# Causal attention and quantized gated FFN, each with residual and layernorm

A Trainium2 kernel in Tile, and a series of changes to it. Each change is traced through the code, then its result is given.

The kernel runs 32 passes, one per pair of heads (4 batches of 8 pairs), and `SLOT` fixes the order in which each pass traces its units. `s_unit` finds row maxima, `max_unit` writes them as extra contraction rows of the query tile, `st_unit` forms transposed probabilities, `av_unit` accumulates values and `end_unit` normalises. Projections after the first six, the output projection and FFN are closures in `fill`, which `filler` runs between the steps of a pass and `need` runs on demand. Most matrices are split into high and low float32r parts and multiplied on the Tensor engine, while the Vector, Scalar and GpSimd engines evacuate, exponentiate and split. Tile slots per tag, together with dependencies that follow the code order, order the engines, and q, k, v, the FFN weights and the first layernorm's output are also stored in DRAM tiles.

## The reference

~~~python
import numpy as np
import jax
import jax.numpy as jnp
def _softmax(x, axis=-1):
    return jax.nn.softmax(x, axis=axis)
def _gelu(x):
    return jax.nn.gelu(x, approximate=True)
def _silu(x):
    return jax.nn.silu(x)
def _sigmoid(x):
    return jax.nn.sigmoid(x)
def _layernorm(x, axis=-1, eps=1e-05):
    m = jnp.mean(x, axis=axis, keepdims=True)
    v = jnp.var(x, axis=axis, keepdims=True)
    return (x - m) / jnp.sqrt(v + eps)
def _scatter_add(tgt, idx, src, axis=0):
    return tgt.at[idx].add(src)
def _segment_sum(src, seg, n):
    return jax.ops.segment_sum(src, seg, n)
kernel_name = 'mk_seq_postln_d1_jaxref_r4_b56138'
def setup_inputs(seed: int=0):
    np.random.seed(seed)
    _w = jnp.asarray
    def _L0_attn_setup():
        import jax, jax.numpy as jnp
        import numpy as np
        import math
        D_MODEL = 512
        NUM_HEADS = 16
        HEAD_DIM = D_MODEL // NUM_HEADS
        key = jax.random.key(seed)
        k_x, k_wqkv, k_bqkv, k_wo, k_bo = jax.random.split(key, 5)
        B, S = (2, 512)
        scale = 1.0 / math.sqrt(D_MODEL)
        return {'x': jax.random.normal(k_x, (B, S, D_MODEL), dtype=jnp.float32), 'w_qkv': jax.random.normal(k_wqkv, (3 * D_MODEL, D_MODEL), dtype=jnp.float32) * scale, 'b_qkv': jax.random.normal(k_bqkv, (3 * D_MODEL,), dtype=jnp.float32) * 0.01, 'w_out': jax.random.normal(k_wo, (D_MODEL, D_MODEL), dtype=jnp.float32) * scale, 'b_out': jax.random.normal(k_bo, (D_MODEL,), dtype=jnp.float32) * 0.01}
    _L0_attn_in = _L0_attn_setup()
    def _L0_ffn_setup():
        import jax, jax.numpy as jnp
        import numpy as np
        ZERO_POINT = 128.0
        def _dequant(wq, scale):
            return (wq.astype(jnp.float32) - ZERO_POINT) * scale[:, None]
        key = jax.random.key(seed)
        ks = jax.random.split(key, 7)
        H, I = (512, 2048)
        B, S = (2, 512)
        hidden_state = jax.random.normal(ks[0], (B, S, H), dtype=jnp.float32)
        gate_w = jax.random.randint(ks[1], (I, H), 0, 64, dtype=jnp.int32)
        up_w = jax.random.randint(ks[2], (I, H), 0, 64, dtype=jnp.int32)
        down_w = jax.random.randint(ks[3], (H, I), 0, 64, dtype=jnp.int32)
        gate_scale = jax.random.uniform(ks[4], (I,), dtype=jnp.float32) * 0.02
        up_scale = jax.random.uniform(ks[5], (I,), dtype=jnp.float32) * 0.02
        down_scale = jax.random.uniform(ks[6], (H,), dtype=jnp.float32) * 0.02
        return {'hidden_state': hidden_state, 'gate_w': gate_w, 'gate_scale': gate_scale, 'up_w': up_w, 'up_scale': up_scale, 'down_w': down_w, 'down_scale': down_scale}
    _L0_ffn_in = _L0_ffn_setup()
    _d = {'L0_attn_x': _L0_attn_in['x'], 'L0_attn_w_qkv': _L0_attn_in['w_qkv'], 'L0_attn_b_qkv': _L0_attn_in['b_qkv'], 'L0_attn_w_out': _L0_attn_in['w_out'], 'L0_attn_b_out': _L0_attn_in['b_out'], 'L0_ffn_gate_w': _L0_ffn_in['gate_w'], 'L0_ffn_gate_scale': _L0_ffn_in['gate_scale'], 'L0_ffn_up_w': _L0_ffn_in['up_w'], 'L0_ffn_up_scale': _L0_ffn_in['up_scale'], 'L0_ffn_down_w': _L0_ffn_in['down_w'], 'L0_ffn_down_scale': _L0_ffn_in['down_scale']}
    _x0 = _d['L0_attn_x']
    _d['L0_attn_x'] = jax.random.normal(jax.random.fold_in(jax.random.key(seed), 1), (4, 512, 512), dtype=_x0.dtype)
    del _x0
    return _d
def reference(L0_attn_x, L0_attn_w_qkv, L0_attn_b_qkv, L0_attn_w_out, L0_attn_b_out, L0_ffn_gate_w, L0_ffn_gate_scale, L0_ffn_up_w, L0_ffn_up_scale, L0_ffn_down_w, L0_ffn_down_scale):
    def _L0_attn_ref(x, w_qkv, b_qkv, w_out, b_out):
        import jax, jax.numpy as jnp
        import numpy as np
        import math
        D_MODEL = 512
        NUM_HEADS = 16
        HEAD_DIM = D_MODEL // NUM_HEADS
        B, S, D = x.shape
        H, Hd = (NUM_HEADS, HEAD_DIM)
        qkv = jnp.einsum('bsd,ed->bse', x, w_qkv) + b_qkv
        qkv = qkv.reshape(B, S, 3, H, Hd)
        q = jnp.transpose(qkv[:, :, 0], (0, 2, 1, 3))
        k = jnp.transpose(qkv[:, :, 1], (0, 2, 1, 3))
        v = jnp.transpose(qkv[:, :, 2], (0, 2, 1, 3))
        scores = jnp.einsum('bhqd,bhkd->bhqk', q, k) / math.sqrt(Hd)
        causal = jnp.triu(jnp.full((S, S), -jnp.inf, dtype=scores.dtype), k=1)
        scores = scores + causal[None, None]
        attn = jax.nn.softmax(scores, axis=-1)
        out = jnp.einsum('bhqk,bhkd->bhqd', attn, v)
        out = jnp.transpose(out, (0, 2, 1, 3)).reshape(B, S, D)
        return jnp.einsum('bsd,ed->bse', out, w_out) + b_out
    def _L0_ffn_ref(hidden_state, gate_w, gate_scale, up_w, up_scale, down_w, down_scale):
        import jax, jax.numpy as jnp
        import numpy as np
        ZERO_POINT = 128.0
        def _dequant(wq, scale):
            return (wq.astype(jnp.float32) - ZERO_POINT) * scale[:, None]
        Wg = _dequant(gate_w, gate_scale)
        Wu = _dequant(up_w, up_scale)
        Wd = _dequant(down_w, down_scale)
        g = jnp.einsum('bsh,ih->bsi', hidden_state, Wg)
        u = jnp.einsum('bsh,ih->bsi', hidden_state, Wu)
        h = jax.nn.silu(g) * u
        return jnp.einsum('bsi,hi->bsh', h, Wd)
    x = L0_attn_x
    x = _layernorm(x + _L0_attn_ref(x, L0_attn_w_qkv, L0_attn_b_qkv, L0_attn_w_out, L0_attn_b_out), axis=-1)
    x = _layernorm(x + _L0_ffn_ref(x, L0_ffn_gate_w, L0_ffn_gate_scale, L0_ffn_up_w, L0_ffn_up_scale, L0_ffn_down_w, L0_ffn_down_scale), axis=-1)
    return x
_drawn_inputs = setup_inputs
def setup_inputs(seed=0):
    import zlib
    import numpy as np
    out = dict(_drawn_inputs(seed))
    spreads = {}
    factors = {}
    for name, (base, spread) in spreads.items():
        noise = np.random.default_rng([zlib.crc32(name.encode()), seed]).standard_normal(out[name].shape)
        drawn = base * np.exp(spread * noise) if base else spread * noise
        out[name] = jnp.asarray(drawn.astype(out[name].dtype))
    for name, factor in factors.items():
        out[name] = (out[name] * factor).astype(out[name].dtype)
    return out
~~~

## The kernel

This version passes the check below.

~~~python
import math
from contextlib import ExitStack
import concourse.bass as bass
import concourse.tile as tile
from concourse import mybir
from concourse.bass import ts
from concourse.masks import make_identity
from concourse._compat import with_exitstack
F32 = mybir.dt.float32
F32R = mybir.dt.float32r
I32 = mybir.dt.int32
AF = mybir.ActivationFunctionType
ALU = mybir.AluOpType
AX = mybir.AxisListType
PSUM = bass.MemoryType.PSUM
EPS = 1e-5
ZERO_POINT = 128.0
MASKED = -3.0e38
HI, LO = 0, 1
NBA, NBF = 5, 3
NKT = 3
TLS = True
NQ = 2
NU = 69
GROUP = 4
PREFETCH = 6
BACKLOG = 12.0
CENG = "d"
SLOT = "Q T0 | S0 S1 a3 V | e T1 | S2 | T2 A0 | S3 A1 | T3 M | A2"
PHI = ("act", "act", "act", "act")
PLO = ("pool", "pool", "pool", "pool")
@with_exitstack
def tile_attention_ffn_postln(
    ctx: ExitStack,
    tc: tile.TileContext,
    x: bass.AP,
    xT: bass.AP,
    w_qkT: bass.AP,
    w_vT: bass.AP,
    b_qk: bass.AP,
    b_v: bass.AP,
    w_outT: bass.AP,
    b_out: bass.AP,
    gate_wT: bass.AP,
    gate_s: bass.AP,
    up_wT: bass.AP,
    up_s: bass.AP,
    down_wT: bass.AP,
    down_s: bass.AP,
    out: bass.AP,
):
    nc = tc.nc
    P = 128
    B, D, S = xT.shape
    FF = gate_wT.shape[1]
    HD = 32
    NDC = D // P
    NFC = FF // P
    NT = S // P
    NP = D // (2 * HD)
    NPAIR = B * NP
    QSCALE = 1.0 / math.sqrt(HD)
    HALF = P // 2
    DR = bass.MemoryType.DRAM
    const = ctx.enter_context(tc.tile_pool(name="const", bufs=1))
    small = ctx.enter_context(tc.tile_pool(name="small", bufs=4))
    work = ctx.enter_context(tc.tile_pool(name="work", bufs=2))
    ps = ctx.enter_context(tc.tile_pool(name="ps", bufs=1, space=PSUM))
    dram = ctx.enter_context(tc.tile_pool(name="dram", bufs=1, space=DR))
    def bank(name, fill=False):
        return ps.tile([P, S], F32, tag="f" if fill else "a", name=name, bufs=NBF if fill else NBA)
    def u(name, dt=F32R):
        return work.tile([P, S], dt, tag="u", name=name, bufs=NU)
    ident = const.tile([P, P], F32, name="ident")
    make_identity(nc, ident)
    ident_r = const.tile([P, P], F32R, name="ident_r")
    nc.vector.tensor_copy(ident_r, ident)
    mask = const.tile([P, S], F32, name="mask")
    nc.gpsimd.memset(mask, 0.0)
    nc.gpsimd.affine_select(
        out=mask[:, S - P :], in_=mask[:, S - P :], compare_op=ALU.is_ge, fill=MASKED, base=0,
        pattern=[[-1, P]], channel_multiplier=1,
    )
    eps = const.tile([P, 1], F32, name="eps")
    nc.gpsimd.memset(eps, EPS)
    neghalf = const.tile([P, 1], F32, name="neghalf")
    nc.gpsimd.memset(neghalf, -0.5)
    q_dram = dram.tile([B, NDC, 3 * P, S], F32, name="q_dram")
    k_dram = dram.tile([B, NDC, 3 * P, S], F32, name="k_dram")
    v_dram = dram.tile([B, NT * 2, P, D], F32, name="v_dram")
    w_dram = dram.tile([3 * NFC, P, S], F32, name="w_dram")
    x1_dram = dram.tile([B * S, D], F32, name="x1_dram")
    bqk_sb = const.tile([P, 2 * NDC], F32, name="bqk_sb")
    bv_sb = const.tile([P, D], F32, name="bv_sb")
    bo_sb = const.tile([P, D], F32, name="bo_sb")
    ds_sb = const.tile([P, D], F32, name="ds_sb")
    gs_sb = const.tile([P, NFC], F32, name="gs_sb")
    us_sb = const.tile([P, NFC], F32, name="us_sb")
    gh_sb = const.tile([P, NFC], F32, name="gh_sb")
    gu_sb = const.tile([P, NFC], F32, name="gu_sb")
    def to_hi(eng, hi, src):
        if eng == "pool":
            nc.gpsimd.tensor_scalar(hi, src, 1.0, 1.0, ALU.mult, ALU.mult)
        elif eng == "dve":
            nc.vector.tensor_copy(hi, src)
        else:
            nc.scalar.copy(hi, src)
    def to_lo(eng, lo, src, hi):
        e = nc.gpsimd if eng == "pool" else nc.vector
        e.tensor_tensor(lo, src, hi.bitcast(F32), ALU.subtract)
    def split(name, src, hi_eng, lo_eng):
        hi, lo = u(f"{name}_hi"), u(f"{name}_lo")
        to_hi(hi_eng, hi, src)
        to_lo(lo_eng, lo, src, hi)
        return hi, lo
    PAIRS = ((HI, HI), (HI, LO), (LO, HI))
    ws, xs, done = {}, {}, set()
    def load_w(t, c, src, engs):
        s = u(f"ws_{t}_{c}", F32)
        nc.sync.dma_start(s, src)
        ws[t, c] = split(f"w_{t}_{c}", s, *engs)
    def load_x(b, c, engs):
        s = u(f"xs_{b}_{c}", F32)
        nc.sync.dma_start(s, xT[b, ts(c, P), :])
        xs[b, c] = split(f"x_{b}_{c}", s, *engs)
    def qk_unit(b, t, hg):
        a = bank(f"qk_{b}_{t}_{hg}", True)
        n = 0
        for c in range(NDC):
            for hw, hx in PAIRS:
                nc.tensor.matmul(
                    a, ws[t, c][hw][:, ts(hg, P)], xs[b, c][hx],
                    start=(n == 0), stop=(n == 3 * NDC - 1),
                )
                n += 1
        hi, lo = u(f"qkh_{b}_{t}_{hg}"), u(f"qkl_{b}_{t}_{hg}")
        bias = bqk_sb[:, t * NDC + hg : t * NDC + hg + 1]
        nc.scalar.activation(hi, a, AF.Identity, bias=bias)
        nc.vector.scalar_tensor_tensor(lo, a, bias, hi.bitcast(F32), ALU.add, ALU.subtract)
        done.add(("qk", b, t, hg))
        dst = (q_dram, k_dram)[t][b, hg].rearrange("(i p) s -> p i s", p=P)
        twice = hi.bitcast(F32).unsqueeze(1).to_broadcast([P, 2, S])
        if t == 0:
            nc.sync.dma_start(dst[:, 0::2, :], twice)
            nc.sync.dma_start(dst[:, 1, :], lo.bitcast(F32))
        else:
            nc.sync.dma_start(dst[:, 0:2, :], twice)
            nc.sync.dma_start(dst[:, 2, :], lo.bitcast(F32))
    def v_unit(b, tt):
        a = bank(f"v_{b}_{tt}", True)
        n = 0
        for c in range(NDC):
            for hx, hw in PAIRS:
                nc.tensor.matmul(
                    a, xs[b, c][hx][:, ts(tt, P)], ws[2, c][hw],
                    start=(n == 0), stop=(n == 3 * NDC - 1),
                )
                n += 1
        v = u(f"v_{b}_{tt}", F32)
        nc.vector.tensor_tensor(v, a, bv_sb, ALU.add)
        for l, part in enumerate(split(f"v_{b}_{tt}", v, "act", "pool")):
            nc.sync.dma_start(v_dram[b, 2 * tt + l], part.bitcast(F32))
        done.add(("v", b, tt))
    k_tiles, v_tiles = [], []
    for i in range(NKT):
        k_tiles.append(const.tile([P, 2, S], F32R, name=f"kstack{i}"))
    for i in range(2):
        vt = const.tile([P, 2, 2 * NT, HALF], F32R, name=f"vpair{i}")
        nc.gpsimd.memset(vt.bitcast(F32), 0.0)
        v_tiles.append(vt)
    sel = work.tile([P, 2, S], F32, tag="p", name="sel")
    nc.gpsimd.memset(sel[96:100], 0.0)
    for r in (0, 2):
        nc.gpsimd.affine_select(
            out=sel[96:100], in_=sel[96:100], compare_op=ALU.not_equal, fill=1.0, base=-r,
            pattern=[[-1, 2], [0, S]], channel_multiplier=1,
        )
    for kt in k_tiles:
        nc.gpsimd.tensor_scalar(kt[96:100], sel[96:100], 1.0, 1.0, ALU.mult, ALU.mult)
    spread_f = const.tile([8, 4, HD], F32, name="spread_f")
    nc.gpsimd.memset(spread_f, 0.0)
    for r in (0, 4):
        nc.gpsimd.affine_select(
            out=spread_f, in_=spread_f, compare_op=ALU.not_equal, fill=1.0, base=-r,
            pattern=[[-1, 4], [0, HD]], channel_multiplier=1,
        )
    spread = const.tile([8, 4, HD], F32R, name="spread")
    nc.gpsimd.tensor_scalar(spread, spread_f, 1.0, 1.0, ALU.mult, ALU.mult)
    qst, kst, vst = {}, {}, {}
    def load_qk(t):
        b, hp = divmod(t, NP)
        need({("qk", b, i, hp // 2) for i in (0, 1)})
        hg, r0 = hp // 2, (hp % 2) * 2
        q = work.tile([P, 2, S], F32R, tag="qstack", name=f"qst_{t}", bufs=NQ)
        k = k_tiles[t % NKT]
        for dst, src in ((q, q_dram), (k, k_dram)):
            nc.sync.dma_start(
                dst[0:96].bitcast(F32),
                src[b, hg].rearrange("(r h) s -> r h s", h=4)[:, r0 : r0 + 2, :],
            )
        qst[t], kst[t] = q, k
    def load_v(t):
        b, hp = divmod(t, NP)
        need({("v", b, tt) for tt in range(NT)})
        v = v_tiles[t % 2]
        for j in range(2):
            h = 2 * hp + j
            nc.sync.dma_start(
                v[:, j].bitcast(F32)[:, :, j * HD : (j + 1) * HD],
                v_dram[b, :, :, h * HD : (h + 1) * HD].rearrange("c p d -> p c d"),
            )
        vst[t] = v
    mx, tot, rt = {}, {}, {}
    def s_unit(t, qt):
        n = (qt + 1) * P
        if qt == 0:
            mx[t] = small.tile([P, NT, 2], F32, tag="mx", name=f"mx_{t}")
            tot[t] = small.tile([P, NT, 2], F32, tag="tot", name=f"tot_{t}")
        if qt < 2:
            a = bank(f"sc_{t}_{qt}")
            sc = [a[:, j * n : (j + 1) * n] for j in range(2)]
        else:
            sc = [bank(f"sc_{t}_{qt}_{j}")[:, :n] for j in range(2)]
        for j in range(2):
            nc.tensor.matmul(
                sc[j], qst[t][0:96, j, ts(qt, P)], kst[t][0:96, j, :n], start=True, stop=True
            )
        for j in range(2):
            nc.vector.tensor_tensor_reduce(
                sc[j], sc[j], mask[:, S - n :], 1.0, MASKED, ALU.add, ALU.max,
                mx[t][:, qt, j : j + 1],
            )
        nms = small.tile([P, 2], F32, tag="nms", name=f"nms_{t}_{qt}")
        nc.vector.tensor_scalar(nms, mx[t][:, qt, :], -QSCALE, None, ALU.mult)
        for j in range(2):
            nc.scalar.activation(
                sc[j], sc[j], AF.Exp, bias=nms[:, j : j + 1], scale=QSCALE,
                accum_out=tot[t][:, qt, j : j + 1],
            )
    def rows(name, hl, k):
        a = bank(name)
        for qt in range(NT):
            nc.tensor.transpose(a[0:k, ts(qt, P)].bitcast(F32R), hl[:, qt], ident_r)
        return a
    def max_unit(t):
        hl = small.tile([P, NT, 2, 2], F32R, tag="mhl", name=f"mhl_{t}")
        nc.vector.tensor_scalar(hl[:, :, HI, :], mx[t], -1.0, None, ALU.mult)
        nc.vector.scalar_tensor_tensor(
            hl[:, :, LO, :], mx[t], -1.0, hl[:, :, HI, :].bitcast(F32), ALU.mult, ALU.subtract
        )
        a = rows(f"mrow_{t}", hl.rearrange("p t l j -> p t (l j)"), 4)
        for j in range(2):
            nc.scalar.copy(qst[t][96:100, j, :], a[0:4, :])
    pT, avs = {}, {}
    def st_unit(t, kc):
        n = S - kc * P
        if kc >= 2:
            a = bank(f"st_{t}_{kc}")
            st = [a[:, j * n : (j + 1) * n] for j in range(2)]
        else:
            st = [bank(f"st_{t}_{kc}_{j}")[:, :n] for j in range(2)]
        p = work.tile([P, 2, S], F32, tag="p", name=f"p_{t}_{kc}")[:, :, :n]
        for j in range(2):
            nc.tensor.matmul(
                st[j], kst[t][0:100, j, ts(kc, P)], qst[t][0:100, j, kc * P :],
                start=True, stop=True,
            )
        if kc >= 2:
            nc.scalar.activation(
                p, a[:, : 2 * n].rearrange("p (j n) -> p j n", j=2), AF.Exp, scale=QSCALE
            )
        else:
            for j in range(2):
                nc.scalar.activation(p[:, j, :], st[j], AF.Exp, scale=QSCALE)
        nc.gpsimd.affine_select(
            out=p[:, :, :P], in_=p[:, :, :P], compare_op=ALU.is_ge, fill=0.0, base=0,
            pattern=[[0, 2], [1, P]], channel_multiplier=-1,
        )
        hl = work.tile([P, 2, 2, n], F32R, tag=f"pT{kc}", name=f"pT_{t}_{kc}", bufs=1)
        to_hi(PHI[kc], hl[:, HI], p)
        to_lo(PLO[kc], hl[:, LO], p, hl[:, HI])
        pT[t, kc] = hl
    def av_unit(t, kc):
        if kc == 0:
            avs[t] = bank(f"av_{t}")
        hl = pT.pop((t, kc))
        for j in range(2):
            for l in (HI, LO):
                nc.tensor.matmul(
                    avs[t][:, kc * P :], vst[t][:, j, 2 * kc : 2 * kc + 2, :].rearrange("p l d -> p (l d)"), hl[:, l, j, :],
                    start=(kc == j == l == 0), stop=(kc == NT - 1 and j == l == 1),
                )
    oT, oT_f = {}, {}
    def end_unit(t):
        b, hp = divmod(t, NP)
        hg, odd = hp // 2, hp % 2
        a = avs.pop(t)
        low = u(f"vlow_{t}", F32)
        nc.scalar.copy(low[0:HALF], a[HALF:P, :])
        if not odd:
            oT_f[b, hg] = u(f"oTf_{b}_{hg}", F32)
            rt[b, hg] = small.tile([P, NT, 4], F32, tag="rt", name=f"rt_{b}_{hg}")
        o = oT_f[b, hg]
        nc.vector.tensor_tensor(
            o[odd * HALF : (odd + 1) * HALF], a[0:HALF, :], low[0:HALF], ALU.add
        )
        r = rt[b, hg]
        nc.vector.reciprocal(r[:, :, 2 * odd : 2 * odd + 2], tot[t])
        if odd:
            hl = small.tile([P, NT, 2, 4], F32R, tag="rhl", name=f"rhl_{b}_{hg}")
            nc.vector.tensor_copy(hl[:, :, HI, :], r)
            nc.vector.tensor_tensor(
                hl[:, :, LO, :], r, hl[:, :, HI, :].bitcast(F32), ALU.subtract
            )
            a = rows(f"rrow_{t}", hl.rearrange("p t l j -> p t (l j)"), 8)
            r8 = u(f"r8_{t}")
            nc.scalar.copy(r8[0:8], a[0:8, :])
            nc.tensor.matmul(
                a, spread.rearrange("r h d -> r (h d)"), r8[0:8], start=True, stop=True
            )
            nc.vector.tensor_tensor(o, a, o, ALU.mult)
            oT[b, hg] = split(f"oT_{b}_{hg}", o, "pool", "pool")
    def layernorm(tag, dst, src):
        st = small.tile([P, 6], F32, tag="st", name=f"st_{tag}")
        nc.vector.bn_stats(st, src)
        mv = small.tile([P, 2], F32, tag="mv", name=f"mv_{tag}")
        nc.vector.bn_aggr(mv, st)
        var = small.tile([P, 1], F32, tag="var", name=f"var_{tag}")
        nc.gpsimd.tensor_tensor(var, mv[:, 1:2], eps, ALU.add)
        rstd = small.tile([P, 1], F32, tag="rstd", name=f"rstd_{tag}")
        nc.gpsimd.tensor_tensor(rstd, var, neghalf, ALU.pow)
        nc.vector.tensor_scalar(dst, src, mv[:, 0:1], rstd, ALU.subtract, ALU.mult)
    X1 = {}
    def out_unit(b, tt):
        t = u(f"xres_{b}_{tt}", F32)
        nc.sync.dma_start(t, x[ts(b * NT + tt, P), :])
        nc.gpsimd.tensor_tensor(t, t, bo_sb, ALU.add)
        a = bank(f"op_{b}_{tt}", True)
        n = 0
        for c in range(NDC):
            for ho, hw in PAIRS:
                nc.tensor.matmul(
                    a, oT[b, c][ho][:, ts(tt, P)], ws[3, c][hw],
                    start=(n == 0), stop=(n == 3 * NDC - 1),
                )
                n += 1
        nc.vector.tensor_tensor(t, a, t, ALU.add)
        layernorm(f"a{b}_{tt}", t, t)
        nc.sync.dma_start(x1_dram[ts(b * NT + tt, P), :], t)
        X1[b, tt] = t
    def w_source(i):
        kind, fc = divmod(i, NFC)
        if kind == 2:
            return down_wT[ts(fc, P), :]
        return (gate_wT, up_wT)[kind][:, ts(fc, P)].rearrange("(c p) n -> p c n", p=P)
    def load_wf(b, i):
        w = u(f"w_{b}_{i}")
        if b > 0:
            nc.sync.dma_start(w.bitcast(F32), w_dram[i])
            return w
        s = u(f"wi_{i}", I32)
        nc.sync.dma_start(s if i >= 2 * NFC else s.rearrange("p (c n) -> p c n", n=P), w_source(i))
        if CENG[i % len(CENG)] == "d":
            nc.vector.tensor_scalar(w, s, -ZERO_POINT, None, ALU.add)
        else:
            nc.gpsimd.tensor_scalar(w, s, -ZERO_POINT, 1.0, ALU.add, ALU.mult)
        nc.sync.dma_start(w_dram[i], w.bitcast(F32))
        return w
    NG = NFC // GROUP
    w_order = []
    for g in range(NG):
        for fc in range(g * GROUP, (g + 1) * GROUP):
            w_order += [fc, NFC + fc]
        w_order += [2 * NFC + fc for fc in range(g * GROUP, (g + 1) * GROUP)]
    w_stream = [(b, i) for b in range(B) for i in w_order]
    wf = {}
    w_pos = [0]
    def prefetch(b, i):
        upto = b * len(w_order) + w_order.index(i) + PREFETCH
        while w_pos[0] < min(upto + 1, len(w_stream)):
            bb, ii = w_stream[w_pos[0]]
            wf[bb, ii] = load_wf(bb, ii)
            w_pos[0] += 1
    x1T = {}
    def x1T_unit(b, c):
        a = bank(f"tx_{b}_{c}", True)
        for tt in range(NT):
            nc.tensor.transpose(a[:, ts(tt, P)], X1[b, tt][:, ts(c, P)], ident)
        hi, lo = u(f"x1h_{b}_{c}"), u(f"x1l_{b}_{c}")
        nc.scalar.copy(hi, a)
        to_lo("dve", lo, a, hi)
        x1T[b, c] = hi, lo
    gate_ps, hs = {}, {}
    def gate_unit(b, fc, up):
        i = fc + (NFC if up else 0)
        prefetch(b, i)
        a = bank(f"gu_{b}_{i}", True)
        w = wf.pop((b, i))
        n = 0
        for c in range(NDC):
            for l in (HI, LO):
                nc.tensor.matmul(
                    a, w[:, ts(c, P)], x1T[b, c][l], start=(n == 0), stop=(n == 2 * NDC - 1)
                )
                n += 1
        if not up:
            th = u(f"th_{b}_{fc}", F32)
            nc.scalar.activation(th, a, AF.Tanh, scale=gh_sb[:, fc : fc + 1])
            nc.vector.scalar_tensor_tensor(th, th, 1.0, a, ALU.add, ALU.mult)
            gate_ps[b, fc] = th
        else:
            h = u(f"h_{b}_{fc}", F32)
            nc.vector.scalar_tensor_tensor(
                h, a, gu_sb[:, fc : fc + 1], gate_ps.pop((b, fc)), ALU.mult, ALU.mult
            )
            hs[b, fc] = split(f"h_{b}_{fc}", h, "act", "pool")
    ys = {}
    def down_unit(b, g, tt):
        fcs = range(g * GROUP, (g + 1) * GROUP)
        for fc in fcs:
            prefetch(b, 2 * NFC + fc)
        a = bank(f"dn_{b}_{g}_{tt}", True)
        n = 0
        for fc in fcs:
            for l in (HI, LO):
                nc.tensor.matmul(
                    a, hs[b, fc][l][:, ts(tt, P)], wf[b, 2 * NFC + fc],
                    start=(n == 0), stop=(n == 2 * GROUP - 1),
                )
                n += 1
        if g == 0:
            y = u(f"y_{b}_{tt}", F32)
            nc.scalar.copy(y, a)
            ys[b, tt] = y
            return
        y = ys[b, tt]
        nc.vector.tensor_tensor(y, a, y, ALU.add)
        if g == NG - 1:
            nc.gpsimd.tensor_tensor(y, y, ds_sb, ALU.mult)
            nc.gpsimd.tensor_tensor(y, y, X1[b, tt], ALU.add)
            layernorm(f"f{b}_{tt}", y, y)
            nc.sync.dma_start(out[ts(b * NT + tt, P), :], y)
    def ffn_units(b):
        units = [(0.5, lambda c=c: x1T_unit(b, c)) for c in range(NDC)]
        for g in range(NG):
            for fc in range(g * GROUP, (g + 1) * GROUP):
                units += [(1.73, lambda fc=fc, up=up: gate_unit(b, fc, up)) for up in (0, 1)]
            units += [(0.43 * GROUP, lambda g=g, tt=tt: down_unit(b, g, tt)) for tt in range(NT)]
        return units
    for c in range(NDC):
        load_w(0, c, w_qkT[ts(c, P), 0:D], ("act", "dve"))
        load_x(0, c, ("dve", "pool"))
    nc.sync.dma_start(bqk_sb, b_qk)
    for c in range(NDC):
        load_w(1, c, w_qkT[ts(c, P), D : 2 * D], ("act", "dve"))
    for c in range(NDC):
        load_w(2, c, w_vT[ts(c, P), :], ("act", "dve"))
    nc.sync.dma_start(bv_sb, b_v.partition_broadcast(P))
    def late_loads():
        nc.sync.dma_start(bo_sb, b_out.partition_broadcast(P))
        nc.sync.dma_start(ds_sb, down_s.partition_broadcast(P))
        nc.sync.dma_start(gs_sb, gate_s)
        nc.sync.dma_start(us_sb, up_s)
        nc.vector.tensor_scalar(gh_sb, gs_sb, 0.5, None, ALU.mult)
        nc.vector.tensor_tensor(gu_sb, gh_sb, us_sb, ALU.mult)
        for c in range(NDC):
            load_w(3, c, w_outT[ts(c, P), :], ("act", "pool"))
    def qk_units(b, hgs):
        return [(2.6, lambda t=t, hg=hg: qk_unit(b, t, hg)) for hg in hgs for t in range(2)]
    def v_units(b):
        return [(2.6, lambda tt=tt: v_unit(b, tt)) for tt in range(NT)]
    fill = []
    def filler(us):
        while fill and us > 0:
            w, f = fill.pop(0)
            f()
            us -= w
    def need(units):
        while units - done:
            fill.pop(0)[1]()
    for _, f in qk_units(0, [0]) + v_units(0):
        f()
    fill += qk_units(0, [1, 2, 3])
    for b in range(1, B):
        fill.append((0, lambda b=b: [load_x(b, c, ("act", "pool")) for c in range(NDC)]))
        fill += qk_units(b, [0]) + v_units(b) + qk_units(b, [1, 2, 3])
    late_loads()
    load_qk(0)
    load_v(0)
    load_qk(1)
    for qt in range(NT):
        s_unit(0, qt)
    max_unit(0)
    NSUB = len(SLOT.split("|"))
    def end(t):
        end_unit(t)
        b, hp = divmod(t, NP)
        if hp == NP - 1:
            fill[0:0] = [(2.6, lambda tt=tt: out_unit(b, tt)) for tt in range(NT)]
            fill.extend(ffn_units(b))
    for t in range(NPAIR):
        b, hp = divmod(t, NP)
        nxt = t + 1 < NPAIR
        for i, ops in enumerate(SLOT.split("|")):
            for op in ops.split():
                k = op[0]
                n = int(op[1]) if len(op) > 1 else 0
                if k == "S" and nxt:
                    s_unit(t + 1, n)
                elif k == "M" and nxt:
                    max_unit(t + 1)
                elif k == "T":
                    st_unit(t, n)
                elif k == "A":
                    av_unit(t, n)
                elif k == "E":
                    end(t)
                elif k == "a" and t > 0:
                    av_unit(t - 1, n)
                elif k == "e" and t > 0:
                    end(t - 1)
                elif k == "Q" and t + 2 < NPAIR:
                    load_qk(t + 2)
                elif k == "V" and nxt:
                    load_v(t + 1)
            left = 0 if b == 0 else BACKLOG
            steps = (NP - hp) * NSUB - i
            filler(max(0, sum(w for w, _ in fill) - left) / steps)
    for op in SLOT.replace("|", " ").split():
        if op[0] == "a":
            av_unit(NPAIR - 1, int(op[1]))
        elif op[0] == "e":
            end(NPAIR - 1)
    for _, f in fill:
        f()
def kernel(**inputs):
    import numpy as np
    import concourse.bacc as bacc
    from concourse.bass_utils import run_bass_kernel_spmd
    a = {k: np.asarray(v) for k, v in inputs.items()}
    x = a["L0_attn_x"]
    B, S, D = x.shape
    FF = a["L0_ffn_gate_w"].shape[0]
    w_qkv, b_qkv = a["L0_attn_w_qkv"], a["L0_attn_b_qkv"]
    def by_dim(v):
        v = v[: 2 * D].reshape(2 * D // 128, 4, 32, -1)
        return v.transpose(0, 2, 1, 3).reshape(2 * D, -1)
    laid = {
        "x": x.reshape(B * S, D),
        "xT": x.transpose(0, 2, 1),
        "w_qkT": by_dim(w_qkv).T,
        "w_vT": w_qkv[2 * D :].T,
        "b_qk": by_dim(b_qkv).reshape(2 * D // 128, 128).T,
        "b_v": b_qkv[2 * D :].reshape(1, D),
        "w_outT": a["L0_attn_w_out"].T,
        "b_out": a["L0_attn_b_out"].reshape(1, D),
        "gate_wT": a["L0_ffn_gate_w"].T,
        "gate_s": a["L0_ffn_gate_scale"].reshape(FF // 128, 128).T,
        "up_wT": a["L0_ffn_up_w"].T,
        "up_s": a["L0_ffn_up_scale"].reshape(FF // 128, 128).T,
        "down_wT": a["L0_ffn_down_w"].T,
        "down_s": a["L0_ffn_down_scale"].reshape(1, D),
    }
    nc = bacc.Bacc("TRN2", target_bir_lowering=False, num_devices=1)
    arrays, args = {}, []
    for name, v in laid.items():
        v = np.ascontiguousarray(v)
        arrays[f"in_{name}_dram"] = v
        args.append(
            nc.dram_tensor(
                f"in_{name}_dram", v.shape, mybir.dt.from_np(v.dtype), kind="ExternalInput"
            ).ap()
        )
    args.append(nc.dram_tensor("out_0_dram", (B * S, D), F32, kind="ExternalOutput").ap())
    with tile.TileContext(nc, schedule_with_timeline_sim=TLS) as tc:
        tile_attention_ffn_postln(tc, *args)
    r = run_bass_kernel_spmd(nc, [arrays], core_ids=[0])
    return r.results[0]["out_0_dram"].reshape(B, S, D)
~~~

## The check

Each version is built for the chip and then run in the instruction-level simulator with its race detector on. The run must end, and the outputs must be finite and agree with the reference within bounds. A version can fail by a data race (a PSUM bank conflict among them), a semaphore race, a deadlock, NaN or inf, wrong values, a read of memory that it has not written, or a refusal by the build. The simulator fills memory that was never written with NaN and refuses most reads of bytes that still belong to an earlier tile. Tile gives a tile its slot at its first write; tiles of one tag take their slots in the order in which the code first writes them, while other ready work may be reordered; a deadlock over slots is found when the kernel is built.

## Change 1, to the kernel above

~~~diff
--- before.py
+++ after.py
@@ -26,9 +26,9 @@
 PREFETCH = 6
 BACKLOG = 12.0
 CENG = "d"
-SLOT = "Q T0 | S0 S1 a3 V | e T1 | S2 | T2 A0 | S3 A1 | T3 M | A2"
-PHI = ("act", "act", "act", "act")
-PLO = ("pool", "pool", "pool", "pool")
+SLOT = "Q T0 | S0 S1 a3 V | e T1 | S2 | T2 A0 | T3 S3 M | A1 A2"
+PHI = ("dve", "dve", "dve", "dve")
+PLO = ("pool", "dve", "pool", "dve")
 @with_exitstack
 def tile_attention_ffn_postln(
     ctx: ExitStack,
~~~

The change reorders `SLOT` so that `S3` and `M` follow `T3` and `A1` moves to the last step with `A2`, and moves the `PHI` and part of the `PLO` work to the Vector engine. Two things are to be checked: whether the five "a" banks and single-buffered `pT` tags can always be released in the new order, and whether `max_unit` still follows every `s_unit` and precedes `st_unit` of its pair.

In code order each unit reads its own score banks before the next unit takes any: `s_unit` and `st_unit` take one or two, `rows` takes one. Only `avs[t]` outlives its unit. It is taken at `A0` and read out at `e` of the next pass, which stands before that pass's `A0`. So at most 1 + 2 = 3 of `NBA` = 5 banks are open at any first write. `A0`, `A1` and `A2` read `pT0` to `pT2` before `T0`, `T1` and `T2` of the next pass write them again; `a3` in step two reads `pT3` before `T3` in step six. Every release precedes the next writer.

`S0 S1`, `S2` and `S3` for pair t + 1 stand in steps two, four and six, and `M` closes step six. `T0` of that pair comes in the next pass, so `qst[t + 1][96:100]` is filled before any `st_unit` reads it. `PHI` now selects `nc.vector.tensor_copy`, and `PLO` selects `nc.vector.tensor_tensor` for kc 1 and 3; they form the same high part and remainder.

Verdict: it passes the check.

Result: the version passed the check.

## Change 2, on top of change 1

~~~diff
--- before.py
+++ after.py
@@ -21,7 +21,7 @@
 NKT = 3
 TLS = True
 NQ = 2
-NU = 69
+NU = 62
 GROUP = 4
 PREFETCH = 6
 BACKLOG = 12.0
@@ -114,7 +114,7 @@
         to_lo(lo_eng, lo, src, hi)
         return hi, lo
     PAIRS = ((HI, HI), (HI, LO), (LO, HI))
-    ws, xs, done = {}, {}, set()
+    ws, xs, done, st_done, av_done = {}, {}, set(), set(), set()
     def load_w(t, c, src, engs):
         s = u(f"ws_{t}_{c}", F32)
         nc.sync.dma_start(s, src)
@@ -190,6 +190,7 @@
     def load_qk(t):
         b, hp = divmod(t, NP)
         need({("qk", b, i, hp // 2) for i in (0, 1)})
+        assert t < NKT or (t - NKT, NT - 1) in st_done
         hg, r0 = hp // 2, (hp % 2) * 2
         q = work.tile([P, 2, S], F32R, tag="qstack", name=f"qst_{t}", bufs=NQ)
         k = k_tiles[t % NKT]
@@ -202,6 +203,7 @@
     def load_v(t):
         b, hp = divmod(t, NP)
         need({("v", b, tt) for tt in range(NT)})
+        assert t < 2 or (t - 2, NT - 1) in av_done
         v = v_tiles[t % 2]
         for j in range(2):
             h = 2 * hp + j
@@ -213,6 +215,7 @@
     mx, tot, rt = {}, {}, {}
     def s_unit(t, qt):
         n = (qt + 1) * P
+        st_done.add((t, "S", sum((t, "S", i) in st_done for i in range(1, NT + 1)) + 1))
         if qt == 0:
             mx[t] = small.tile([P, NT, 2], F32, tag="mx", name=f"mx_{t}")
             tot[t] = small.tile([P, NT, 2], F32, tag="tot", name=f"tot_{t}")
@@ -243,6 +246,8 @@
             nc.tensor.transpose(a[0:k, ts(qt, P)].bitcast(F32R), hl[:, qt], ident_r)
         return a
     def max_unit(t):
+        assert (t, "S", NT) in st_done
+        st_done.add((t, "M"))
         hl = small.tile([P, NT, 2, 2], F32R, tag="mhl", name=f"mhl_{t}")
         nc.vector.tensor_scalar(hl[:, :, HI, :], mx[t], -1.0, None, ALU.mult)
         nc.vector.scalar_tensor_tensor(
@@ -254,6 +259,7 @@
     pT, avs = {}, {}
     def st_unit(t, kc):
         n = S - kc * P
+        assert (t, "M") in st_done
         if kc >= 2:
             a = bank(f"st_{t}_{kc}")
             st = [a[:, j * n : (j + 1) * n] for j in range(2)]
@@ -280,10 +286,13 @@
         to_hi(PHI[kc], hl[:, HI], p)
         to_lo(PLO[kc], hl[:, LO], p, hl[:, HI])
         pT[t, kc] = hl
+        st_done.add((t, kc))
     def av_unit(t, kc):
         if kc == 0:
             avs[t] = bank(f"av_{t}")
         hl = pT.pop((t, kc))
+        av_done.add((t, kc))
+        assert kc < NT - 1 or all((t, i) in av_done for i in range(NT))
         for j in range(2):
             for l in (HI, LO):
                 nc.tensor.matmul(
@@ -294,6 +303,7 @@
     def end_unit(t):
         b, hp = divmod(t, NP)
         hg, odd = hp // 2, hp % 2
+        assert (t, NT - 1) in av_done
         a = avs.pop(t)
         low = u(f"vlow_{t}", F32)
         nc.scalar.copy(low[0:HALF], a[HALF:P, :])
~~~

The change lowers `NU` from 69 to 62 and adds the sets `st_done` and `av_done` with assertions on the order of units while the kernel is traced. Two things are to be checked: whether 62 slots of tag "u" suffice for the tiles that must be live together, and whether every assertion holds for the order that `SLOT` and the code around its loop produce.

In code order the "u" tiles live in batch 0 are 32 from `ws`, 8 from `xs`, at most 6 from `oT`, 3 in a `v_unit`, one `oTf` and one `vlow`: 51. The last step of pass 7 has `steps` = 1 and drains `fill`, so all projections end before `end(7)` adds FFN work. From then on there are 8 of `ws[3]`, 8 `oT`, 8 `X1` of two batches, 8 `x1T`, 10 weights (four down plus `PREFETCH`), 8 `hs`, 4 `y`. That is 54, and with one `oTf`, one `vlow` or `r8`, one `wi`, a `th` and an `h` it is 59, under 62.

`load_qk(t + 2)` in pass t asks for `(t - 1, 3)`, which `T3` added one pass earlier. `load_v(t + 1)` asks for `a3` of pair t - 1, which stands before `V`. `M` follows four `s_unit` calls, which number themselves 1 to 4. `T0` follows the previous pass's `M`, `a3` follows `A0` to `A2`, and `e` follows `a3`, also after the loop. Pairs 0 to 2 pass by `t < NKT`, and pairs 0 and 1 by `t < 2`.

Verdict: it passes the check.

Result: the version passed the check.

## Change 3, on top of change 2

~~~diff
--- before.py
+++ after.py
@@ -21,11 +21,12 @@
 NKT = 3
 TLS = True
 NQ = 2
-NU = 62
+NU = 58
 GROUP = 4
 PREFETCH = 6
 BACKLOG = 12.0
 CENG = "d"
+TAGS = {"th": 4, "low": 2, "oTf": 2, "wi": 3, "w": 14}
 SLOT = "Q T0 | S0 S1 a3 V | e T1 | S2 | T2 A0 | T3 S3 M | A1 A2"
 PHI = ("dve", "dve", "dve", "dve")
 PLO = ("pool", "dve", "pool", "dve")
@@ -69,8 +70,9 @@
     dram = ctx.enter_context(tc.tile_pool(name="dram", bufs=1, space=DR))
     def bank(name, fill=False):
         return ps.tile([P, S], F32, tag="f" if fill else "a", name=name, bufs=NBF if fill else NBA)
-    def u(name, dt=F32R):
-        return work.tile([P, S], dt, tag="u", name=name, bufs=NU)
+    def u(name, dt=F32R, tag="u"):
+        n = NU if tag == "u" else TAGS[tag]
+        return work.tile([P, S], dt, tag=tag, name=name, bufs=n)
     ident = const.tile([P, P], F32, name="ident")
     make_identity(nc, ident)
     ident_r = const.tile([P, P], F32R, name="ident_r")
@@ -305,10 +307,10 @@
         hg, odd = hp // 2, hp % 2
         assert (t, NT - 1) in av_done
         a = avs.pop(t)
-        low = u(f"vlow_{t}", F32)
+        low = u(f"vlow_{t}", F32, "low")
         nc.scalar.copy(low[0:HALF], a[HALF:P, :])
         if not odd:
-            oT_f[b, hg] = u(f"oTf_{b}_{hg}", F32)
+            oT_f[b, hg] = u(f"oTf_{b}_{hg}", F32, "oTf")
             rt[b, hg] = small.tile([P, NT, 4], F32, tag="rt", name=f"rt_{b}_{hg}")
         o = oT_f[b, hg]
         nc.vector.tensor_tensor(
@@ -323,7 +325,7 @@
                 hl[:, :, LO, :], r, hl[:, :, HI, :].bitcast(F32), ALU.subtract
             )
             a = rows(f"rrow_{t}", hl.rearrange("p t l j -> p t (l j)"), 8)
-            r8 = u(f"r8_{t}")
+            r8 = u(f"r8_{t}", F32R, "low")
             nc.scalar.copy(r8[0:8], a[0:8, :])
             nc.tensor.matmul(
                 a, spread.rearrange("r h d -> r (h d)"), r8[0:8], start=True, stop=True
@@ -364,11 +366,11 @@
             return down_wT[ts(fc, P), :]
         return (gate_wT, up_wT)[kind][:, ts(fc, P)].rearrange("(c p) n -> p c n", p=P)
     def load_wf(b, i):
-        w = u(f"w_{b}_{i}")
+        w = u(f"w_{b}_{i}", F32R, "w")
         if b > 0:
             nc.sync.dma_start(w.bitcast(F32), w_dram[i])
             return w
-        s = u(f"wi_{i}", I32)
+        s = u(f"wi_{i}", I32, "wi")
         nc.sync.dma_start(s if i >= 2 * NFC else s.rearrange("p (c n) -> p c n", n=P), w_source(i))
         if CENG[i % len(CENG)] == "d":
             nc.vector.tensor_scalar(w, s, -ZERO_POINT, None, ALU.add)
@@ -414,12 +416,12 @@
                 )
                 n += 1
         if not up:
-            th = u(f"th_{b}_{fc}", F32)
+            th = u(f"th_{b}_{fc}", F32, "th")
             nc.scalar.activation(th, a, AF.Tanh, scale=gh_sb[:, fc : fc + 1])
             nc.vector.scalar_tensor_tensor(th, th, 1.0, a, ALU.add, ALU.mult)
             gate_ps[b, fc] = th
         else:
-            h = u(f"h_{b}_{fc}", F32)
+            h = u(f"h_{b}_{fc}", F32, "th")
             nc.vector.scalar_tensor_tensor(
                 h, a, gu_sb[:, fc : fc + 1], gate_ps.pop((b, fc)), ALU.mult, ALU.mult
             )
@@ -480,11 +482,13 @@
     def v_units(b):
         return [(2.6, lambda tt=tt: v_unit(b, tt)) for tt in range(NT)]
     fill = []
+    credit = [0.0]
     def filler(us):
-        while fill and us > 0:
+        credit[0] += us
+        while fill and credit[0] > 0:
             w, f = fill.pop(0)
             f()
-            us -= w
+            credit[0] -= w
     def need(units):
         while units - done:
             fill.pop(0)[1]()
@@ -535,7 +539,7 @@
                     load_v(t + 1)
             left = 0 if b == 0 else BACKLOG
             steps = (NP - hp) * NSUB - i
-            filler(max(0, sum(w for w, _ in fill) - left) / steps)
+            filler((max(0, sum(w for w, _ in fill) - left) - credit[0]) / steps)
     for op in SLOT.replace("|", " ").split():
         if op[0] == "a":
             av_unit(NPAIR - 1, int(op[1]))
~~~

The change gives `th`/`h`, `vlow`/`r8`, `oTf`, `wi` and the 14-buffer `w` tiles their own tags, sets `NU` to 58, and makes `filler` carry a credit. Two things are to be checked: whether 14 "w" slots cover a group's `down_unit` weights together with `PREFETCH`, and whether the slots of "u" and all `TAGS` entries fit in SBUF with the other pools.

A group in `w_order` has eight gate and up weights followed by four down weights, and `prefetch` loads `PREFETCH` = 6 positions beyond the one asked for. During `down_unit` four down weights are being read and six of the next group are loaded, so 10 of the 14 "w" slots are in use. During `gate_unit` it is 7. The count covers the lifetimes.

A [P, S] tile of a four-byte type takes 2 KiB per partition. "u" has 58 slots and `TAGS` adds 4 + 2 + 2 + 3 + 14 = 25, so 83 slots take 166 KiB. `p` takes 8 KiB, `qstack` 8 KiB, and `pT0` to `pT3` take 8 + 6 + 4 + 2 = 20 KiB. The `work` pool asks for 202 KiB.

`const` already holds 12 KiB of k tiles, 8 KiB of v tiles, 8 KiB in `mask`, `bv_sb`, `bo_sb` and `ds_sb`, and 2 KiB in the identity and spread tiles: 30 KiB. The Trainium skill ("SBUF — State Buffer") gives about 208 KiB usable of 224 KiB per partition. 202 + 30 = 232 KiB exceeds both, so `work` cannot be placed.

Verdict: the build refuses it.

Result: the version was refused by the build.

~~~text
ValueError: Not enough space for pool "work" with 202 kb per partition, max_allocated=0 in MemoryType.SB. There was 175.625 kb per partition left
  Pool allocated at kernel.py:68
  line 590, in kernel: tile_attention_ffn_postln(tc, *args)
~~~

## Change 4, on top of change 2

~~~diff
--- before.py
+++ after.py
@@ -21,11 +21,12 @@
 NKT = 3
 TLS = True
 NQ = 2
-NU = 62
+NU = 58
 GROUP = 4
 PREFETCH = 6
 BACKLOG = 12.0
 CENG = "d"
+TAGS = {"th": 4, "low": 2, "oTf": 2, "wi": 3, "w": 14}
 SLOT = "Q T0 | S0 S1 a3 V | e T1 | S2 | T2 A0 | T3 S3 M | A1 A2"
 PHI = ("dve", "dve", "dve", "dve")
 PLO = ("pool", "dve", "pool", "dve")
@@ -69,8 +70,9 @@
     dram = ctx.enter_context(tc.tile_pool(name="dram", bufs=1, space=DR))
     def bank(name, fill=False):
         return ps.tile([P, S], F32, tag="f" if fill else "a", name=name, bufs=NBF if fill else NBA)
-    def u(name, dt=F32R):
-        return work.tile([P, S], dt, tag="u", name=name, bufs=NU)
+    def u(name, dt=F32R, tag="u"):
+        n = NU if tag == "u" else TAGS[tag]
+        return work.tile([P, S], dt, tag=tag, name=name, bufs=n)
     ident = const.tile([P, P], F32, name="ident")
     make_identity(nc, ident)
     ident_r = const.tile([P, P], F32R, name="ident_r")
@@ -305,10 +307,10 @@
         hg, odd = hp // 2, hp % 2
         assert (t, NT - 1) in av_done
         a = avs.pop(t)
-        low = u(f"vlow_{t}", F32)
+        low = u(f"vlow_{t}", F32, "low")
         nc.scalar.copy(low[0:HALF], a[HALF:P, :])
         if not odd:
-            oT_f[b, hg] = u(f"oTf_{b}_{hg}", F32)
+            oT_f[b, hg] = u(f"oTf_{b}_{hg}", F32, "oTf")
             rt[b, hg] = small.tile([P, NT, 4], F32, tag="rt", name=f"rt_{b}_{hg}")
         o = oT_f[b, hg]
         nc.vector.tensor_tensor(
@@ -323,7 +325,7 @@
                 hl[:, :, LO, :], r, hl[:, :, HI, :].bitcast(F32), ALU.subtract
             )
             a = rows(f"rrow_{t}", hl.rearrange("p t l j -> p t (l j)"), 8)
-            r8 = u(f"r8_{t}")
+            r8 = u(f"r8_{t}", F32R, "low")
             nc.scalar.copy(r8[0:8], a[0:8, :])
             nc.tensor.matmul(
                 a, spread.rearrange("r h d -> r (h d)"), r8[0:8], start=True, stop=True
@@ -368,7 +370,7 @@
         if b > 0:
             nc.sync.dma_start(w.bitcast(F32), w_dram[i])
             return w
-        s = u(f"wi_{i}", I32)
+        s = u(f"wi_{i}", I32, "wi")
         nc.sync.dma_start(s if i >= 2 * NFC else s.rearrange("p (c n) -> p c n", n=P), w_source(i))
         if CENG[i % len(CENG)] == "d":
             nc.vector.tensor_scalar(w, s, -ZERO_POINT, None, ALU.add)
@@ -414,12 +416,12 @@
                 )
                 n += 1
         if not up:
-            th = u(f"th_{b}_{fc}", F32)
+            th = u(f"th_{b}_{fc}", F32, "th")
             nc.scalar.activation(th, a, AF.Tanh, scale=gh_sb[:, fc : fc + 1])
             nc.vector.scalar_tensor_tensor(th, th, 1.0, a, ALU.add, ALU.mult)
             gate_ps[b, fc] = th
         else:
-            h = u(f"h_{b}_{fc}", F32)
+            h = u(f"h_{b}_{fc}", F32, "th")
             nc.vector.scalar_tensor_tensor(
                 h, a, gu_sb[:, fc : fc + 1], gate_ps.pop((b, fc)), ALU.mult, ALU.mult
             )
@@ -480,11 +482,13 @@
     def v_units(b):
         return [(2.6, lambda tt=tt: v_unit(b, tt)) for tt in range(NT)]
     fill = []
+    credit = [0.0]
     def filler(us):
-        while fill and us > 0:
+        credit[0] += us
+        while fill and credit[0] > 0:
             w, f = fill.pop(0)
             f()
-            us -= w
+            credit[0] -= w
     def need(units):
         while units - done:
             fill.pop(0)[1]()
@@ -535,7 +539,7 @@
                     load_v(t + 1)
             left = 0 if b == 0 else BACKLOG
             steps = (NP - hp) * NSUB - i
-            filler(max(0, sum(w for w, _ in fill) - left) / steps)
+            filler((max(0, sum(w for w, _ in fill) - left) - credit[0]) / steps)
     for op in SLOT.replace("|", " ").split():
         if op[0] == "a":
             av_unit(NPAIR - 1, int(op[1]))
~~~

The change gives `th`/`h`, `vlow`/`r8`, `oTf` and `wi` their own tags, lists an entry "w" in `TAGS` while `load_wf` keeps `w` in "u", lowers `NU` to 58, and adds a filler credit. Two things are to be checked: whether 58 "u" slots hold the live tiles, `w` included, and whether the tags actually used fit in SBUF with enough buffers each.

`load_wf` still calls `u(f"w_{b}_{i}")`, so weights stay in "u". During `down_unit` they number four in use plus six prefetched, 10. With them stand 8 `ws[3]`, 8 `oT`, 8 `X1` of two batches, 8 `x1T`, 8 `hs` and 4 `y`: 54 of 58. In batch 0 the count is 32 `ws`, 8 `xs`, at most 6 `oT` and 3 in a `v_unit`: 49. These two sets do not meet, because pass 7's last step has `steps` = 1, raises `credit[0]` to the whole sum and empties `fill` before `end(7)` adds FFN units.

No tile is created with tag "w"; the entry is only a dictionary value and reserves nothing. The tags used have 4 + 2 + 2 + 3 = 11 slots, and with 58 that makes 69 slots of 2 KiB, the size the printed kernel has with `NU = 69`. In code order `th` and `h` need two of 4 slots, `vlow` and `r8` follow each other and need one of 2, `oTf` needs one of 2 and ends at its `split`, and `wi` needs one of 3.

Verdict: it passes the check.

Result: the version passed the check.

## Change 5, on top of change 2

~~~diff
--- before.py
+++ after.py
@@ -21,11 +21,12 @@
 NKT = 3
 TLS = True
 NQ = 2
-NU = 62
+NU = 44
 GROUP = 4
 PREFETCH = 6
 BACKLOG = 12.0
 CENG = "d"
+TAGS = {"th": 4, "low": 2, "oTf": 2, "wi": 3}
 SLOT = "Q T0 | S0 S1 a3 V | e T1 | S2 | T2 A0 | T3 S3 M | A1 A2"
 PHI = ("dve", "dve", "dve", "dve")
 PLO = ("pool", "dve", "pool", "dve")
@@ -69,8 +70,9 @@
     dram = ctx.enter_context(tc.tile_pool(name="dram", bufs=1, space=DR))
     def bank(name, fill=False):
         return ps.tile([P, S], F32, tag="f" if fill else "a", name=name, bufs=NBF if fill else NBA)
-    def u(name, dt=F32R):
-        return work.tile([P, S], dt, tag="u", name=name, bufs=NU)
+    def u(name, dt=F32R, tag="u"):
+        n = NU if tag == "u" else TAGS[tag]
+        return work.tile([P, S], dt, tag=tag, name=name, bufs=n)
     ident = const.tile([P, P], F32, name="ident")
     make_identity(nc, ident)
     ident_r = const.tile([P, P], F32R, name="ident_r")
@@ -305,10 +307,10 @@
         hg, odd = hp // 2, hp % 2
         assert (t, NT - 1) in av_done
         a = avs.pop(t)
-        low = u(f"vlow_{t}", F32)
+        low = u(f"vlow_{t}", F32, "low")
         nc.scalar.copy(low[0:HALF], a[HALF:P, :])
         if not odd:
-            oT_f[b, hg] = u(f"oTf_{b}_{hg}", F32)
+            oT_f[b, hg] = u(f"oTf_{b}_{hg}", F32, "oTf")
             rt[b, hg] = small.tile([P, NT, 4], F32, tag="rt", name=f"rt_{b}_{hg}")
         o = oT_f[b, hg]
         nc.vector.tensor_tensor(
@@ -323,7 +325,7 @@
                 hl[:, :, LO, :], r, hl[:, :, HI, :].bitcast(F32), ALU.subtract
             )
             a = rows(f"rrow_{t}", hl.rearrange("p t l j -> p t (l j)"), 8)
-            r8 = u(f"r8_{t}")
+            r8 = u(f"r8_{t}", F32R, "low")
             nc.scalar.copy(r8[0:8], a[0:8, :])
             nc.tensor.matmul(
                 a, spread.rearrange("r h d -> r (h d)"), r8[0:8], start=True, stop=True
@@ -368,7 +370,7 @@
         if b > 0:
             nc.sync.dma_start(w.bitcast(F32), w_dram[i])
             return w
-        s = u(f"wi_{i}", I32)
+        s = u(f"wi_{i}", I32, "wi")
         nc.sync.dma_start(s if i >= 2 * NFC else s.rearrange("p (c n) -> p c n", n=P), w_source(i))
         if CENG[i % len(CENG)] == "d":
             nc.vector.tensor_scalar(w, s, -ZERO_POINT, None, ALU.add)
@@ -414,12 +416,12 @@
                 )
                 n += 1
         if not up:
-            th = u(f"th_{b}_{fc}", F32)
+            th = u(f"th_{b}_{fc}", F32, "th")
             nc.scalar.activation(th, a, AF.Tanh, scale=gh_sb[:, fc : fc + 1])
             nc.vector.scalar_tensor_tensor(th, th, 1.0, a, ALU.add, ALU.mult)
             gate_ps[b, fc] = th
         else:
-            h = u(f"h_{b}_{fc}", F32)
+            h = u(f"h_{b}_{fc}", F32, "th")
             nc.vector.scalar_tensor_tensor(
                 h, a, gu_sb[:, fc : fc + 1], gate_ps.pop((b, fc)), ALU.mult, ALU.mult
             )
@@ -480,11 +482,13 @@
     def v_units(b):
         return [(2.6, lambda tt=tt: v_unit(b, tt)) for tt in range(NT)]
     fill = []
+    credit = [0.0]
     def filler(us):
-        while fill and us > 0:
+        credit[0] += us
+        while fill and credit[0] > 0:
             w, f = fill.pop(0)
             f()
-            us -= w
+            credit[0] -= w
     def need(units):
         while units - done:
             fill.pop(0)[1]()
@@ -535,7 +539,7 @@
                     load_v(t + 1)
             left = 0 if b == 0 else BACKLOG
             steps = (NP - hp) * NSUB - i
-            filler(max(0, sum(w for w, _ in fill) - left) / steps)
+            filler((max(0, sum(w for w, _ in fill) - left) - credit[0]) / steps)
     for op in SLOT.replace("|", " ").split():
         if op[0] == "a":
             av_unit(NPAIR - 1, int(op[1]))
~~~

The change moves `th`/`h`, `vlow`/`r8`, `oTf` and `wi` tiles to tags of their own, lowers `NU` from 62 to 44, and makes `filler` carry a credit between calls. Two things are to be checked: whether the counts in `TAGS` cover the lifetimes of the moved tiles, and whether 44 "u" slots suffice for `ws`, `xs` and the other "u" tiles that must be live together.

In code order `vlow` is read before `r8` is written, one `oTf` ends at its `split` before the next starts, each `wi` is read by its own conversion, and `th` with `h` makes two. The counts 2, 2, 3 and 4 cover these lifetimes.

`fill` starts with 42 projection units; `load_qk(2)` makes `need` run two. The other 40 × 2.6 spread over 56 steps, so step k has run ceil(5k/7). `v_unit(2, 0)` is the nineteenth: step 26, in pass 3. `end(1)` in pass 2 has already made `oT[0, 0]`. "u" then holds 32 `ws`, 8 `xs`, 2 `oT`, `v` and its high part: 44. The low part needs a 45th.

`v` and its high part cannot be freed before the subtraction that writes that low part. `xs` of batch 2 waits for its remaining units, whose results are later "u" tiles. 24 `ws` wait for batch 3, whose `xs` are later "u" tiles. `ws[3]` and `oT[0, 0]` wait for `out_unit`, which needs `oT[0, 1]` to `oT[0, 3]`, also later "u" tiles. No holder can release, so the build deadlocks.

Verdict: it deadlocks.

Result: the version deadlocked.

~~~text
DeadlockException: Deadlock detected!
Tile wi_17_2663 (needed by I-2664, InstDMACopy from kernel.py::374) is waiting for a slot of tag 'wi' of pool 'work' (bufs=3); all of that tag's slots are held by wi_0_2648, wi_16_2653, wi_1_2658.
Tile v_2_0_lo_1325 (needed by I-1327, InstTensorTensor from kernel.py::112) is waiting for a slot of tag 'u' of pool 'work' (bufs=44); all of that tag's slots are held by oT_0_0_hi_1014, oT_0_0_lo_1015, v_2_0_1322, v_2_0_hi_1324, w_0_0_hi_128, w_0_0_lo_129, w_0_1_hi_140, w_0_1_lo_141, w_0_2_hi_152, w_0_2_lo_153, w_0_3_hi_164, w_0_3_lo_165, w_1_0_hi_177, w_1_0_lo_178, w_1_1_hi_183, w_1_1_lo_184, w_1_2_hi_189, w_1_2_lo_190, w_1_3_hi_195, w_1_3_lo_196, w_2_0_hi_201, w_2_0_lo_202, w_2_1_hi_207, w_2_1_lo_208, w_2_2_hi_213, w_2_2_lo_214, w_2_3_hi_219, w_2_3_lo_220, w_3_0_hi_354, w_3_0_lo_355, w_3_1_ [cut]
[cut]
~~~

## Change 6, on top of change 2

~~~diff
--- before.py
+++ after.py
@@ -21,11 +21,12 @@
 NKT = 3
 TLS = True
 NQ = 2
-NU = 62
+NU = 58
 GROUP = 4
 PREFETCH = 6
 BACKLOG = 12.0
 CENG = "d"
+TAGS = {"th": 4, "low": 2, "oTf": 2, "wi": 3}
 SLOT = "Q T0 | S0 S1 a3 V | e T1 | S2 | T2 A0 | T3 S3 M | A1 A2"
 PHI = ("dve", "dve", "dve", "dve")
 PLO = ("pool", "dve", "pool", "dve")
@@ -69,8 +70,9 @@
     dram = ctx.enter_context(tc.tile_pool(name="dram", bufs=1, space=DR))
     def bank(name, fill=False):
         return ps.tile([P, S], F32, tag="f" if fill else "a", name=name, bufs=NBF if fill else NBA)
-    def u(name, dt=F32R):
-        return work.tile([P, S], dt, tag="u", name=name, bufs=NU)
+    def u(name, dt=F32R, tag="u"):
+        n = NU if tag == "u" else TAGS[tag]
+        return work.tile([P, S], dt, tag=tag, name=name, bufs=n)
     ident = const.tile([P, P], F32, name="ident")
     make_identity(nc, ident)
     ident_r = const.tile([P, P], F32R, name="ident_r")
@@ -305,10 +307,10 @@
         hg, odd = hp // 2, hp % 2
         assert (t, NT - 1) in av_done
         a = avs.pop(t)
-        low = u(f"vlow_{t}", F32)
+        low = u(f"vlow_{t}", F32, "low")
         nc.scalar.copy(low[0:HALF], a[HALF:P, :])
         if not odd:
-            oT_f[b, hg] = u(f"oTf_{b}_{hg}", F32)
+            oT_f[b, hg] = u(f"oTf_{b}_{hg}", F32, "oTf")
             rt[b, hg] = small.tile([P, NT, 4], F32, tag="rt", name=f"rt_{b}_{hg}")
         o = oT_f[b, hg]
         nc.vector.tensor_tensor(
@@ -323,7 +325,7 @@
                 hl[:, :, LO, :], r, hl[:, :, HI, :].bitcast(F32), ALU.subtract
             )
             a = rows(f"rrow_{t}", hl.rearrange("p t l j -> p t (l j)"), 8)
-            r8 = u(f"r8_{t}")
+            r8 = u(f"r8_{t}", F32R, "low")
             nc.scalar.copy(r8[0:8], a[0:8, :])
             nc.tensor.matmul(
                 a, spread.rearrange("r h d -> r (h d)"), r8[0:8], start=True, stop=True
@@ -368,7 +370,7 @@
         if b > 0:
             nc.sync.dma_start(w.bitcast(F32), w_dram[i])
             return w
-        s = u(f"wi_{i}", I32)
+        s = u(f"wi_{i}", I32, "wi")
         nc.sync.dma_start(s if i >= 2 * NFC else s.rearrange("p (c n) -> p c n", n=P), w_source(i))
         if CENG[i % len(CENG)] == "d":
             nc.vector.tensor_scalar(w, s, -ZERO_POINT, None, ALU.add)
@@ -480,11 +482,13 @@
     def v_units(b):
         return [(2.6, lambda tt=tt: v_unit(b, tt)) for tt in range(NT)]
     fill = []
+    credit = [0.0]
     def filler(us):
-        while fill and us > 0:
+        credit[0] += us
+        while fill and credit[0] > 0:
             w, f = fill.pop(0)
             f()
-            us -= w
+            credit[0] -= w
     def need(units):
         while units - done:
             fill.pop(0)[1]()
@@ -535,7 +539,7 @@
                     load_v(t + 1)
             left = 0 if b == 0 else BACKLOG
             steps = (NP - hp) * NSUB - i
-            filler(max(0, sum(w for w, _ in fill) - left) / steps)
+            filler((max(0, sum(w for w, _ in fill) - left) - credit[0]) / steps)
     for op in SLOT.replace("|", " ").split():
         if op[0] == "a":
             av_unit(NPAIR - 1, int(op[1]))
~~~

The change moves `vlow`/`r8`, `oTf` and `wi` tiles to their own tags, lists "th" in `TAGS` while `th` and `h` stay in "u", lowers `NU` to 58, and adds a filler credit. Two things are to be checked: whether 58 "u" slots hold all live tiles with `th` and `h` among them, and whether "low", "oTf" and "wi" have enough buffers for their lifetimes.

`gate_unit` still calls `u(f"th_{b}_{fc}", F32)` and `u(f"h_{b}_{fc}", F32)`. A `th` lives from the gate unit to the up unit, an `h` until its split, so they add two "u" tiles. During FFN work "u" also holds 8 `ws[3]`, 8 `oT`, 8 `X1`, 8 `x1T`, 10 weights (four down, six prefetched), 8 `hs` and 4 `y`: 54 + 2 = 56 of 58. In batch 0 no `th` exists and the count is 32 `ws`, 8 `xs`, at most 6 `oT` and 3 in a `v_unit`: 49. Pass 7's last step has `steps` = 1, so the credit empties `fill` before FFN work is added and the two sets stay apart.

`vlow` is read by the add before `r8` is written, so "low" has one live of 2. `oTf` ends at the odd pair's `split`: one of 2. Each `wi` is read by its conversion at once: one of 3.

"th" reserves nothing, as no tile carries it. 58 + 2 + 2 + 3 = 65 slots take 130 KiB, less than the 138 KiB of the printed kernel's 69.

Verdict: it passes the check.

Result: the version passed the check.
